# A change to a kernel

A Trainium2 kernel in raw Bass. Each change is traced through the code before it is run; then its result is given, and at the end why.

## The inputs

From the reference program:

~~~python
kernel_name = 'mk_recurrent_d1_jaxref_r4_177763'
_drawn_inputs = setup_inputs
def setup_inputs(seed: int=0):
    np.random.seed(seed)
    _w = jnp.asarray
    def _L0_attn_setup():
        import jax, jax.numpy as jnp
        import numpy as np
        D_INNER = 512
        D_STATE = 16
        DT_RANK = 128
        BATCH = 2
        SEQLEN = 512
        key = jax.random.key(seed)
        ks = jax.random.split(key, 5)
        x = jax.random.normal(ks[0], (BATCH, SEQLEN, D_INNER), dtype=jnp.float32)
        x_proj_w = jax.random.normal(ks[1], (DT_RANK + 2 * D_STATE, D_INNER), dtype=jnp.float32) * (1.0 / np.sqrt(D_INNER))
        dt_proj_w = jax.random.normal(ks[2], (D_INNER, DT_RANK), dtype=jnp.float32) * (1.0 / np.sqrt(DT_RANK))
        dt_proj_b = jax.random.normal(ks[3], (D_INNER,), dtype=jnp.float32) * 0.1
        a_init = jnp.broadcast_to(jnp.arange(1, D_STATE + 1, dtype=jnp.float32)[None, :], (D_INNER, D_STATE))
        A_log = jnp.log(a_init)
        D_param = jnp.ones((D_INNER,), dtype=jnp.float32)
        return {'x': x, 'x_proj_w': x_proj_w, 'dt_proj_w': dt_proj_w, 'dt_proj_b': dt_proj_b, 'A_log': A_log, 'D_param': D_param}
    _L0_attn_in = _L0_attn_setup()
    def _L0_ffn_setup():
        import jax, jax.numpy as jnp
        import numpy as np
        N, S, D = (8, 512, 512)
        O = 512
        E = 8
        K = 2
        key = jax.random.key(seed)
        ks = jax.random.split(key, 5)
        scale_in = 1.0 / np.sqrt(D)
        x = jax.random.normal(ks[0], (N, S, D), dtype=jnp.float32)
        gate_w = jax.random.uniform(ks[1], (D, E), dtype=jnp.float32, minval=-scale_in, maxval=scale_in)
        gate_b = jax.random.uniform(ks[2], (E,), dtype=jnp.float32, minval=-scale_in, maxval=scale_in)
        expert_w = jax.random.uniform(ks[3], (E, D, O), dtype=jnp.float32, minval=-scale_in, maxval=scale_in)
        expert_b = jax.random.uniform(ks[4], (E, O), dtype=jnp.float32, minval=-scale_in, maxval=scale_in)
        return {'x': x, 'gate_w': gate_w, 'gate_b': gate_b, 'expert_w': expert_w, 'expert_b': expert_b}
    _L0_ffn_in = _L0_ffn_setup()
    _d = {'L0_attn_x': _L0_attn_in['x'], 'L0_attn_x_proj_w': _L0_attn_in['x_proj_w'], 'L0_attn_dt_proj_w': _L0_attn_in['dt_proj_w'], 'L0_attn_dt_proj_b': _L0_attn_in['dt_proj_b'], 'L0_attn_A_log': _L0_attn_in['A_log'], 'L0_attn_D_param': _L0_attn_in['D_param'], 'L0_ffn_gate_w': _L0_ffn_in['gate_w'], 'L0_ffn_gate_b': _L0_ffn_in['gate_b'], 'L0_ffn_expert_w': _L0_ffn_in['expert_w'], 'L0_ffn_expert_b': _L0_ffn_in['expert_b']}
    _x0 = _d['L0_attn_x']
    _d['L0_attn_x'] = jax.random.normal(jax.random.fold_in(jax.random.key(seed), 1), (16, 512, 512), dtype=_x0.dtype)
    del _x0
    return _d
def setup_inputs(seed=0):
    import zlib
    import numpy as np
    out = dict(_drawn_inputs(seed))
    spreads = {'L0_attn_D_param': (1.0, 0.2)}
    factors = {}
    for name, (base, spread) in spreads.items():
        noise = np.random.default_rng([zlib.crc32(name.encode()), seed]).standard_normal(out[name].shape)
        drawn = base * np.exp(spread * noise) if base else spread * noise
        out[name] = jnp.asarray(drawn.astype(out[name].dtype))
    for name, factor in factors.items():
        out[name] = (out[name] * factor).astype(out[name].dtype)
    return out
~~~

## The kernel

This version passes the check below. Parts that the changes do not touch are left out, as marked.

~~~python
from contextlib import ExitStack
import concourse.bass as bass
from concourse import mybir
ALU = mybir.AluOpType
ACT = mybir.ActivationFunctionType
F32 = mybir.dt.float32
F32R = mybir.dt.float32r
U32 = mybir.dt.uint32
# ... lines 9 to 28 stand in the diff
    B, T, D = x.shape
    R = dw.shape[0]
    N = alog.shape[2]
    E = gw.shape[1]
    DT, TT = D // P, T // P
    UNITS = DT * N
    NQ = N // QUAD
    GROUPS = E * TT
    ADDS = (E - 1) * TT
    PROJ = R + 2 * N + E
    GROUP_AT = {EXPERTS_FROM + (g * 9) // 5: g for g in range(GROUPS)}
    ctx = ExitStack()
    with ctx:
        def sb(name, shape, dt=F32):
            return ctx.enter_context(nc.sbuf_tensor(name, shape, dt))
        def psum(name, shape):
            return ctx.enter_context(nc.psum_tensor(name, shape, F32))
        def sem(name):
            return ctx.enter_context(nc.semaphore(name))
        w_parts = nc.dram_tensor("w_parts", (E, P, 2 * DT * D), F32, kind="Internal").ap()
        bc_dram = nc.dram_tensor("bc_rows", (B, 2 * N * T), F32, kind="Internal").ap()
        scan_ps = psum("scan_ps", [P, DA_BANKS, T])
        y_ps = psum("y_ps", [P, 2, TT, P])
        exp_ps = psum("exp_ps", [P, 2, D])
        proj_ps = psum("proj_ps", [P, T])
        ident = sb("ident", [P, P])
        xwg_sb = sb("xwg_sb", [P, DT, R + 2 * N + E])
        dw_sb = sb("dw_sb", [P, D])
        db_sb = sb("db_sb", [P, DT])
# ... lines 58 to 64 stand in the diff
        iota = sb("iota", [P, E])
        w_sb = sb("w_sb", [P, 2, 2, DT, D], F32R)
        xn = sb("xn", [P, TT, D])
        stats = sb("stats", [P, TT, 6])
        mv = sb("mv", [P, TT, 2])
# ... lines 70 to 75 stand in the diff
        dun = sb("dun", [P, T])
        bc_row = sb("bc_row", [2 * N, T])
        b_sb = sb("b_sb", [P, N, T])
        c_sb = sb("c_sb", [P, N, T])
        delta = sb("delta", [P, 2, T])
        u_sb = sb("u_sb", [P, 2, T])
        pad = sb("pad", [P, 1])
# ... lines 83 to 89 stand in the diff
        topf = sb("topf", [P, TT, 8])
# ... lines 91 to 98 stand in the diff
        x_in = sem("x_in")
        w_in = [sem("w_in0"), sem("w_in1")]
        b_in = [sem(f"b_in{q}") for q in range(NQ)]
        c_in = [sem(f"c_in{q}") for q in range(NQ)]
# ... lines 103 to 109 left out
        bn_done = sem("bn_done")
        ln_act = sem("ln_act")
        xn_ready = sem("xn_ready")
        proj_done = sem("proj_done")
# ... lines 114 to 122 stand in the diff
        da_ready = sem("da_ready")
        dbx_ready = sem("dbx_ready")
# ... lines 125 to 130 stand in the diff
        eb_step = sem("eb_step")
        w_raw = [sem("w_raw0"), sem("w_raw1")]
        wh_done = sem("wh_done")
        wl_done = sem("wl_done")
        w_kept = [sem("w_kept0"), sem("w_kept1")]
        e_done = sem("e_done")
        e_used = sem("e_used")
        e_added = sem("e_added")
        sig_step = sem("sig_step")
        sig_ready = sem("sig_ready")
        g_ready = sem("g_ready")
        sg_done = sem("sg_done")
        out_sum = sem("out_sum")
        def from_start(count):
            return max(count, 0) if isinstance(count, int) else count
        def is_last(b):
            return isinstance(b, int) and b == B - 1
        def is_first(b):
            return isinstance(b, int) and b == 0
        def step_no(b, name):
            if b is None:
                return LEAD_STEPS.index(name)
            order = [s for s in ORDER if s[0] != "N"] if is_last(b) else ORDER
            return b * len(ORDER) + (len(LEAD_STEPS) + order.index(name))
        def t_copied(b, dt):
            if isinstance(b, int) and b == 0:
                return step_no(None, f"NT{dt}") + 1
# ... lines 158 to 163 stand in the diff
            body(1, 1)
            with eng.Fori(1, B // 2 - 1) as i:
                body(i * 2, 0)
                body(i * 2 + 1, 1)
            body(B - 2, 0)
            body(B - 1, 1)
        @block.sync
        def _(sp):
            def load_x(b):
                sp.dma_start(xn[:], x[bass.ds(b, 1)].rearrange("a (t p) d -> p (a t) d", p=P)).then_inc(x_in, 16)
            def send_bc(b, no):
                sp.wait_ge(proj_used, no + 1)
                sp.dma_start(bc_dram[bass.ds(b, 1), :].rearrange("a (r t) -> (a r) t", t=T),
                             bc_row[:]).then_inc(bc_out, 16)
            def load_bc(b, q, which):
                dst, s, base = (b_sb, b_in, 0) if which == "b" else (c_sb, c_in, N * T)
                src = bc_dram[bass.ds(b, 1), base + q * QUAD * T:base + (q + 1) * QUAD * T]
                src = src.rearrange("a f -> (a f)").partition_broadcast(P)
                sp.dma_start(dst[:, q * QUAD:(q + 1) * QUAD, :].rearrange("p n t -> p (n t)"),
                             src).then_inc(s[q], 16)
            def load_w(e):
                sp.dma_start(w_sb[:, e % 2].rearrange("p h c o -> p (h c o)").bitcast(F32), w_parts[e]).then_inc(w_in[e % 2], 16)
            def load_raw(e):
                for c in range(DT):
                    sp.wait_ge(wl_done, from_start(e * DT + c - 1))
                    sp.dma_start(xo[:, c % 2], ew[e, c * P:(c + 1) * P, :]).then_inc(w_raw[c % 2], 16)
            def keep_parts(e):
                sp.wait_ge(wl_done, (e + 1) * DT)
                sp.dma_start(w_parts[e], w_sb[:, e % 2].rearrange("p h c o -> p (h c o)").bitcast(F32)).then_inc(w_kept[e % 2], 16)
            load_x(0)
            for dst, src in ((xwg_sb[:, :, 0:R + 2 * N], xw.rearrange("(c k) r -> k c r", k=P)), (dw_sb[:], dw),
# ... lines 195 to 198 left out
                sp.dma_start(dst, src).then_inc(w_const, 16)
            sp.wait_ge(proj_done, step_no(None, "NT3") + 1)
            load_x(1)
            send_bc(0, step_no(None, "NS"))
            sp.wait_ge(bc_out, 16)
# ... lines 204 to 206 left out
            def load_xo(b, tt):
                sp.wait_ge(out_st[tt % 2], (b * 2 + tt // 2) * 16)
                sp.dma_start(xo[:, tt % 2], x[bass.ds(b, 1), tt * P:(tt + 1) * P, :].rearrange("a p d -> (a p) d")
                             ).then_inc(xo_in[tt % 2], 16)
            def store(b, tt):
                sp.wait_ge(out_sum, b * TT + tt + 1)
                sp.dma_start(out[bass.ds(b, 1), tt * P:(tt + 1) * P, :].rearrange("a p d -> (a p) d"),
                             xo[:, tt % 2]).then_inc(out_st[tt % 2], 16)
            def batch(b, par):
# ... lines 216 to 220 left out
                else:
                    for tt in range(2):
                        load_xo(b - 1, tt)
                    for e in range(2, E):
                        sp.wait_ge(e_done, b * GROUPS + (e - 1) * TT)
# ... lines 226 to 232 left out
                                store(b - 1, tt)
                        if e == 6 and not is_last(b):
# ... lines 235 to 250 stand in the diff
                    load_x(b + 2)
                send_bc(b + 1, step_no(b, "NS"))
            over_batches(sp, batch)
            for tt in range(2):
                load_xo(B - 1, tt)
            for tt in range(2):
                store(B - 1, tt)
                load_xo(B - 1, tt + 2)
            for tt in range(2, TT):
                store(B - 1, tt)
            for tt in range(2):
                sp.wait_ge(out_st[tt], B * 2 * 16)
        @block.gpsimd
        def _(pool):
            nc.gpsimd.memset(ident[:], 0.0).then_inc(const_p, 1)
# ... lines 266 to 268 left out
            pool.wait_ge(const_p, 2 + E)
            nc.gpsimd.affine_select(out=ident[:], in_=ident[:], compare_op=ALU.not_equal, fill=1.0,
                                    base=0, pattern=[[-1, P]], channel_multiplier=1).then_inc(const_p, 1)
            for half_no in range(2):
                pool.wait_ge(const_p, 3 + E + half_no)
# ... lines 274 to 276 left out
            def dbx_quad(b, j):
                dt, q = j // NQ, j % NQ
                if q == 0:
                    pool.wait_ge(u_ready, b * DT + dt + 1)
                if dt == 0:
                    pool.wait_ge(b_in[q], (b + 1) * 16)
                pool.wait_ge(scanned, from_start((b * DT * NQ + j - 1) * QUAD))
# ... lines 284 to 293 stand in the diff
                nc.gpsimd.tensor_tensor(xo[:, tt % 2], xo[:, tt % 2], s_sb[:, tt], ALU.add).then_inc(out_sum, 1)
            def batch(b, par):
                for j in range(DT * NQ):
                    dbx_quad(b, j)
                    if not is_first(b):
# ... lines 299 to 307 stand in the diff
                add_x(B - 1, tt)
        @block.scalar
        def _(act):
            def ln_root(b):
                act.wait_ge(bn_done, b * 8 + 3)
# ... lines 313 to 318 stand in the diff
                    act.wait_ge(u_ready, b * DT)
                    act.wait_ge(xd_ready, b * DT)
                    act.wait_ge(xl_ready, b * DT)
                nc.scalar.activation(xT[:, dt, :], proj_ps[:], ACT.Copy).then_inc(proj_used, 1)
            def split_x(b, dt):
                act.wait_ge(proj_used, t_copied(b, dt))
                act.wait_ge(e_done, b * GROUPS)
                act.wait_ge(xl_ready, from_start((b - 1) * DT + dt + 1))
                nc.scalar.activation(xh[:, dt, :], xT[:, dt, :], ACT.Copy).then_inc(xh_ready, 1)
            def copy_tok(b, pair, no):
                act.wait_ge(proj_done, no + 1)
                act.wait_ge(half_ready, b)
                nc.scalar.activation(tok[:, 2 * pair:2 * pair + 2, :],
                                     proj_ps[:, 0:2 * PROJ].rearrange("p (t r) -> p t r", r=PROJ),
                                     ACT.Copy).then_inc(proj_used, 1)
            def copy_dun(no):
                act.wait_ge(proj_done, no + 1)
                nc.scalar.activation(dun[:], proj_ps[:], ACT.Copy).then_inc(proj_used, 1)
            def copy_bc(b, no):
                act.wait_ge(proj_done, no + 1)
                act.wait_ge(bc_out, b * 16)
                nc.scalar.activation(bc_row[:], proj_ps[0:2 * N, :], ACT.Copy).then_inc(proj_used, 1)
            def softplus(b, dt, no):
                k = b * DT + dt
                act.wait_ge(proj_done, no + 1)
# ... lines 344 to 352 stand in the diff
                nc.scalar.activation(exp_part, exp_part, ACT.Ln, bias=1.0).then_inc(sp_ready, 1)
            def times_d(b, dt):
                act.wait_ge(proj_used, t_copied(b, dt))
                act.wait_ge(xd_used, b * DT + dt)
                nc.scalar.activation(xD[:], xT[:, dt, :], ACT.Copy,
                                     scale=dpar_sb[:, dt:dt + 1]).then_inc(xd_ready, 1)
            def da_unit(b, par, j):
# ... lines 360 to 372 stand in the diff
                e, tt = g // TT, g % TT
                G = b * GROUPS + g
                act.wait_ge(e_done, G + 1)
# ... lines 376 to 407 stand in the diff
                copy_t(0, dt, step_no(None, f"NT{dt}"))
            for pair in range(2):
                copy_tok(0, pair, step_no(None, f"NX{pair}"))
            copy_dun(step_no(None, "NR"))
            copy_bc(0, step_no(None, "NS"))
            softplus(0, 0, step_no(None, "NZ0"))
            act.wait_ge(a_ready, 1)
            def batch(b, par):
                nxt = not is_last(b)
# ... lines 417 to 422 stand in the diff
                        if name[:2] == "NT":
                            copy_t(b + 1, int(name[2]), no)
                        elif name[:2] == "NX":
                            copy_tok(b + 1, int(name[2]), no)
                        elif name == "NR":
                            copy_dun(no)
                        elif name == "NS":
                            copy_bc(b + 1, no)
                        elif name == "NZ0":
                            softplus(b + 1, 0, no)
                        elif name[0] == "Z":
                            softplus(b, int(name[1]), no)
                    if j == 0:
# ... lines 436 to 445 stand in the diff
                    if j == Y_AT and not is_first(b):
                        copy_y(b - 1, DT - 1)
                    if j % N == 12 and j >= N:
                        copy_y(b, j // N - 1)
                    if not is_first(b) and SIG_AT <= j < SIG_AT + 6:
# ... lines 451 to 459 stand in the diff
                    sigmoid(B - 1, pair, part)
        @block.vector
        def _(dve):
            def ln_stats(b, tt):
                dve.wait_ge(x_in, (b + 1) * 16)
                nc.vector.bn_stats(stats[:, tt, :], xn[:, tt, :]).then_inc(bn_done if tt == TT - 1 else bn_part, 1)
            def ln_var(b):
                dve.wait_ge(bn_part, (b + 1) * (TT - 1))
                dve.wait_ge(bn_done, b * 8 + 1)
                nc.vector.memset(pad[:], 0.0)
                for tt in range(TT):
                    last = nc.vector.bn_aggr(mv[:, tt, :], stats[:, tt, :])
                last.then_inc(bn_done, 1)
                dve.wait_ge(bn_done, b * 8 + 2)
                nc.vector.tensor_scalar(vpe[:], mv[:, :, 1], LN_EPS, None, ALU.add).then_inc(bn_done, 1)
            def ln_newton(b):
                dve.wait_ge(ln_act, b * 2 + 2)
                c = b * 8 + 3
                nc.vector.tensor_tensor(newt[:], rstd[:], rstd[:], ALU.mult).then_inc(bn_done, 1)
                dve.wait_ge(bn_done, c + 1)
                nc.vector.tensor_tensor(newt[:], newt[:], vpe[:], ALU.mult).then_inc(bn_done, 1)
                dve.wait_ge(bn_done, c + 2)
                nc.vector.tensor_scalar(newt[:], newt[:], -0.5, 1.5, ALU.mult, ALU.add).then_inc(bn_done, 1)
# ... lines 483 to 503 stand in the diff
            def split_x(b, dt):
                dve.wait_ge(xh_ready, b * DT + dt + 1)
                nc.vector.tensor_tensor(xl[:, dt, :], xT[:, dt, :], xh[:, dt, :].bitcast(F32),
                                        ALU.subtract).then_inc(xl_ready, 1)
            def split_w(e, c):
                dve.wait_ge(w_raw[c % 2], (e * (DT // 2) + c // 2 + 1) * 16)
                if c == 0:
                    dve.wait_ge(e_done, from_start((e - 1) * TT))
                    dve.wait_ge(w_kept[e % 2], e // 2 * 16)
                high = w_sb[:, e % 2, 0, c, :]
                nc.vector.tensor_copy(high, xo[:, c % 2]).then_inc(wh_done, 1)
                dve.wait_ge(wh_done, e * DT + c + 1)
                nc.vector.tensor_tensor(w_sb[:, e % 2, 1, c, :], xo[:, c % 2], high.bitcast(F32),
                                        ALU.subtract).then_inc(wl_done, 1)
            GATE_CHAIN = 5
            def gate(b, par, no):
                dve.wait_ge(proj_used, no + 1)
                c = b * GATE_CHAIN
                nc.vector.tensor_tensor(logit[:], tok[:, :, R + 2 * N:],
                                        gb_sb[:].unsqueeze(1).to_broadcast([P, TT, E]), ALU.add).then_inc(gate_step, 1)
                dve.wait_ge(gate_step, c + 1)
                nc.vector.memset(pad[:], 0.0)
                for tt in range(TT):
                    last = nc.vector.max(top[:, tt, :], logit[:, tt, :])
                last.then_inc(gate_step, 1)
                dve.wait_ge(gate_step, c + 2)
                nc.vector.memset(pad[:], 0.0)
                for tt in range(TT):
                    last = nc.vector.max_index(topi[:, tt, :], top[:, tt, :], logit[:, tt, :])
                last.then_inc(gate_step, 1)
# ... lines 534 to 536 left out
                for tt in range(TT):
                    for s in range(2):
                        last = nc.vector.tensor_scalar(hot[:, s, tt, :], iota[:], topf[:, tt, s:s + 1], 0.5,
                                                       ALU.is_equal, ALU.mult)
                last.then_inc(gate_step, 1)
                dve.wait_ge(gate_step, c + 5)
                dve.wait_ge(e_used, from_start((b - 1) * GROUPS))
                nc.vector.tensor_tensor(half[:, par], hot[:, 0], hot[:, 1], ALU.add).then_inc(half_ready, 1)
            def scan(b, j):
                u = b * UNITS + j
                dve.wait_ge(da_ready, u + 1)
# ... lines 548 to 554 stand in the diff
                u = b * UNITS + j
# ... lines 556 to 580 stand in the diff
            nc.vector.tensor_copy(pick[:], pick_f[:]).then_inc(eb_step, 1)
            nc.vector.memset(eb_sb[:].bitcast(F32), 0.0).then_inc(eb_step, 1)
            dve.wait_ge(eb_step, 2)
            dve.wait_ge(w_const, 9 * 16)
            for lo in (0, 32):
                nc.vector.tensor_copy(eb_sb[lo:lo + E, :], s_sb[lo:lo + E, 0, :]).then_inc(eb_step, 1)
            dve.wait_ge(eb_step, 4)
# ... lines 588 to 594 stand in the diff
                    scan(b, j)
                    if nxt:
                        if j in (15, 16):
                            ln_stats(b + 1, 2 * (j - 15))
                            ln_stats(b + 1, 2 * (j - 15) + 1)
                        if j == 17:
# ... lines 601 to 609 stand in the diff
                        if j == 5:
                            for c in range(DT):
                                split_w(0, c)
                        if j >= 10 and (j - 3) % 7 < DT and (j - 3) // 7 < E:
                            split_w((j - 3) // 7, (j - 3) % 7)
                    name = STEPS.get(j - GATE_LAG)
                    if name == "NX1" and nxt:
# ... lines 617 to 638 stand in the diff
        def _(pe):
            def bank_free(no):
                pe.wait_ge(proj_used, no)
# ... lines 642 to 649 stand in the diff
                last.then_inc(proj_done, 1)
            def x_proj_gate(pair, no):
                bank_free(no)
                for tt in (2 * pair, 2 * pair + 1):
                    for c in range(DT):
                        last = nc.tensor.matmul(proj_ps[:, (tt % 2) * PROJ:(tt % 2 + 1) * PROJ],
                                                xT[:, c, tt * P:(tt + 1) * P], xwg_sb[:, c, :],
                                                start=(c == 0), stop=(c == DT - 1))
                last.then_inc(proj_done, 1)
            def turn_tok(lo, hi, no):
                bank_free(no)
                for tt in range(TT):
                    last = nc.tensor.matmul(proj_ps[0:hi - lo, tt * P:(tt + 1) * P], tok[:, tt, lo:hi],
                                            ident[:], start=True, stop=True, is_transpose=True)
                last.then_inc(proj_done, 1)
            def dt_proj(dt, no):
                bank_free(no)
                nc.tensor.matmul(proj_ps[:], dw_sb[:, dt * P:(dt + 1) * P], dun[:],
                                 start=True, stop=True).then_inc(proj_done, 1)
            def expert(b, g):
                e, tt = g // TT, g % TT
                if g == 0:
                    pe.wait_ge(xl_ready, (b + 1) * DT)
                if tt == 0 and is_first(b):
# ... lines 674 to 680 stand in the diff
                    high, low = xh[:, c, tt * P:(tt + 1) * P], xl[:, c, tt * P:(tt + 1) * P]
                    nc.tensor.matmul(dst, high, w_high[:, c, :], start=(c == 0), stop=False)
                    nc.tensor.matmul(dst, high, w_low[:, c, :], start=False, stop=False)
                    nc.tensor.matmul(dst, low, w_high[:, c, :], start=False, stop=False)
                nc.tensor.matmul(dst, pick[:, e:e + 1].to_broadcast([EB_ROWS, P]), eb_sb[:],
                                 start=False, stop=True).then_inc(e_done, 1)
            def add_y(b, j):
                dt, n = j // N, j % N
                k = b * DT + dt
# ... lines 690 to 699 stand in the diff
                    pe.wait_ge(xd_ready, k + 1)
                    for tt in range(TT):
                        last = nc.tensor.matmul(y[:, tt, :], xD[:, tt * P:(tt + 1) * P], ident[:],
# ... lines 703 to 708 stand in the diff
                elif name[:2] == "NX":
                    x_proj_gate(int(name[2]), no)
                elif name == "NR":
                    turn_tok(0, R, no)
                elif name == "NS":
                    turn_tok(R, R + 2 * N, no)
                elif name == "NZ0":
                    dt_proj(0, no)
            pe.wait_ge(const_p, 5 + E)
# ... lines 718 to 722 left out
            def batch(b, par):
                for j in range(UNITS):
                    name = STEPS.get(j)
                    if name and name[0] == "N":
                        if not is_last(b):
                            steps_for(name, b + 1, step_no(b, name))
                    elif name:
# ... lines 730 to 737 stand in the diff
    import numpy as np
    import concourse.bacc as bacc
# ... lines 740 to 746 left out
    arrays = {
        "x": lay(L0_attn_x),
        "xw": lay(np.asarray(L0_attn_x_proj_w).T),
        "dw": lay(np.asarray(L0_attn_dt_proj_w).T),
# ... lines 751 to 753 left out
        "gw": lay(L0_ffn_gate_w),
        "gb": lay(np.asarray(L0_ffn_gate_b).reshape(1, -1)),
# ... lines 756 to 762 stand in the diff
    build(nc, *args, out)
    r = run_bass_kernel_spmd(nc, [{f"in_{n}": a for n, a in arrays.items()}], core_ids=[0])
    return r.results[0]["out"]
~~~

## The check

Each version is built for the chip and then run in the instruction-level simulator with its race detector on. The run must end, and the outputs must be finite and agree with the reference within bounds. A version can fail by a data race, a semaphore race, a deadlock, NaN or inf, wrong values, a read of memory that it has not written, or a refusal by the build. The simulator fills memory that was never written with NaN and refuses most reads of bytes that still belong to an earlier tile. The race detector takes semaphore waits and drains, with what follows from them, as order. Queue order serves between TensorE's matmuls and transposes, except in the row-tile case below; on another engine it does not order a compute instruction's write after an earlier compute instruction's read, whatever the distance. It also counts as data races, when nothing orders them, two engines on one PSUM bank and 32-partition quadrant, reads included; two matmuls from different row tiles of one tiling mode into one bank and quadrant; and two Pool instructions in which different Q7 cores both read or both write the same 16 partitions, the cores being counted from each operand's start partition. A wait on an engine's compute instruction covers its earlier compute instructions. Most reads of SBUF or PSUM bytes last written under another tensor's name are refused, padding included.

## Change 1, to the kernel above

~~~diff
--- before.py
+++ after.py
@@ -9,20 +9,22 @@
 P = 128
 LN_EPS = 1e-5
 DA_BANKS = 3
-P_SLOTS = 6
+D_SLOTS = 4
 QUAD = 4
-STEPS = {2: "Z1", 18: "Z2", 34: "Z3", 38: "NT0", 40: "NT1", 42: "NT2", 44: "NT3", 45: "NX0", 47: "NX1",
+STEPS = {2: "Z1", 18: "Z2", 31: "Z3", 38: "NT0", 40: "NT1", 42: "NT2", 44: "NT3", 45: "NX0", 47: "NX1",
          49: "NR", 50: "NS", 52: "NZ0"}
 ACT_LAG = 7
+RELU_LAG = 6
+ADD_LAG = 5
 DVE_LAG = 6
 XD_AT = 11
-XD_ADD_AT = 2
+XD_ADD_AT = 1
 GATE_LAG = 6
-EXPERTS_FROM = 4
-Y_AT = 7
-SIG_AT = 7
+EXPERTS_FROM = 5
+Y_AT = 12
+SIG_AT = 4
 G_AT = 2
-TIMES_G_AT = (10, 11, 12, 14)
+TIMES_G_AT = (14, 15, 16, 17)
 LEAD_STEPS = ["NT0", "NT1", "NT2", "NT3", "NX0", "NX1", "NR", "NS", "NZ0"]
 ORDER = list(STEPS.values())
 def build(nc, x, xw, dw, db, alog, dpar, gw, gb, ew, eb, out):
@@ -58,7 +60,7 @@
         a_sb = sb("a_sb", [P, DT, N])
         dpar_sb = sb("dpar_sb", [P, DT])
         gb_sb = sb("gb_sb", [P, E])
-        EB_ROWS = 32 + E
+        EB_ROWS = P
         eb_sb = sb("eb_sb", [EB_ROWS, D], F32R)
         pick_f = sb("pick_f", [EB_ROWS, E])
         pick = sb("pick", [EB_ROWS, E], F32R)
@@ -70,6 +72,7 @@
         vpe = sb("vpe", [P, TT])
         rstd = sb("rstd", [P, TT])
         newt = sb("newt", [P, TT])
+        shift = sb("shift", [P, TT])
         xT = sb("xT", [P, DT, T])
         xh = sb("xh", [P, DT, T], F32R)
         xl = sb("xl", [P, DT, T], F32R)
@@ -83,7 +86,9 @@
         xD = sb("xD", [P, T])
         tok = sb("tok", [P, TT, R + 2 * N + E])
         dbx = sb("dbx", [P, 2, QUAD, T])
-        p_sb = sb("p_sb", [P, P_SLOTS, T])
+        p_sb = sb("p_sb", [P, D_SLOTS, T])
+        h_sb = sb("h_sb", [P, 2, 2, T])
+        pp_sb = sb("pp_sb", [P, 2, 2, T])
         logit = sb("logit", [P, TT, E])
         top = sb("top", [P, TT, 8])
         topi = sb("topi", [P, TT, 8], U32)
@@ -91,8 +96,7 @@
         hot = sb("hot", [P, 2, TT, E])
         half = sb("half", [P, 2, TT, E])
         acc = sb("acc", [P, TT, D])
-        relu = sb("relu", [P, 2, D])
-        sig = relu
+        sig = sb("sig", [P, TT, D])
         s_sb = sb("s_sb", [P, TT, D])
         xo = sb("xo", [P, 2, D])
         w_const = sem("w_const")
@@ -114,9 +118,9 @@
         proj_used = sem("proj_used")
         sp_step = sem("sp_step")
         sp_ready = sem("sp_ready")
+        sp_max = sem("sp_max")
         xd_ready = sem("xd_ready")
         xd_used = sem("xd_used")
-        delta_ready = sem("delta_ready")
         u_ready = sem("u_ready")
         gate_step = sem("gate_step")
         half_ready = sem("half_ready")
@@ -125,6 +129,8 @@
         scanned = sem("scanned")
         p_ready = sem("p_ready")
         p_used = sem("p_used")
+        pp_ready = sem("pp_ready")
+        pp_used = sem("pp_used")
         y_used = sem("y_used")
         xh_ready = sem("xh_ready")
         xl_ready = sem("xl_ready")
@@ -158,6 +164,12 @@
             return step_no(b - 1, f"NT{dt}") + 1
         def back(j, ring):
             return ring if j >= ring else j + UNITS - max(i for i in range(UNITS) if i % ring == j)
+        def on_dve(j):
+            return j % QUAD < 2
+        def dve_no(b, j):
+            return b * (UNITS // 2) + (j // QUAD) * 2 + j % QUAD
+        def quad_no(b, q):
+            return b * (UNITS // QUAD) + q
         block = ctx.enter_context(nc.Block())
         def over_batches(eng, body):
             body(0, 0)
@@ -235,16 +247,27 @@
                             more_input(b)
                 if not is_last(b):
                     sp.wait_ge(bc_out, (b + 2) * 16)
-                    for q in range(NQ):
-                        sp.wait_ge(dbx_ready, b * DT * NQ + (DT - 1) * NQ + q + 1)
-                        load_bc(b + 1, q, "b")
-                        sp.wait_ge(p_ready, b * UNITS + (DT - 1) * N + (q + 1) * QUAD)
-                        load_bc(b + 1, q, "c")
-                    for e in range(2):
-                        sp.wait_ge(e_done, (b + 1) * GROUPS - (1 - e) * TT)
-                        if is_first(b):
-                            sp.wait_ge(w_kept[e], E // 2 * 16)
-                        load_w(e)
+                    next_b(b, 0)
+                    next_b(b, 1)
+                    next_w(b, 0)
+                    next_b(b, 2)
+                    next_c(b, 0)
+                    next_b(b, 3)
+                    next_w(b, 1)
+                    next_c(b, 1)
+                    next_c(b, 2)
+                    next_c(b, 3)
+            def next_b(b, q):
+                sp.wait_ge(dbx_ready, b * DT * NQ + (DT - 1) * NQ + q + 1)
+                load_bc(b + 1, q, "b")
+            def next_c(b, q):
+                sp.wait_ge(pp_ready, quad_no(b, (DT - 1) * NQ + q) + 1)
+                load_bc(b + 1, q, "c")
+            def next_w(b, e):
+                sp.wait_ge(e_done, (b + 1) * GROUPS - (1 - e) * TT)
+                if is_first(b):
+                    sp.wait_ge(w_kept[e], E // 2 * 16)
+                load_w(e)
             def more_input(b):
                 if not (isinstance(b, int) and b == B - 2):
                     sp.wait_ge(proj_done, step_no(b, "NT3") + 1)
@@ -284,10 +307,20 @@
                 nc.gpsimd.tensor_tensor(dbx[:, j % 2], b_sb[:, q * QUAD:(q + 1) * QUAD, :],
                                         u_sb[:, dt % 2, :].unsqueeze(1).to_broadcast([P, QUAD, T]),
                                         ALU.mult).then_inc(dbx_ready, 1)
+            def times_c_pair(b, q):
+                no = quad_no(b, q)
+                if q < NQ:
+                    pool.wait_ge(c_in[q], (b + 1) * 16)
+                pool.wait_ge(scanned, (no + 1) * QUAD)
+                pool.wait_ge(p_ready, dve_no(b, q * QUAD + 1) + 1)
+                pool.wait_ge(pp_used, from_start(no - 1))
+                n = (q % NQ) * QUAD + 2
+                nc.gpsimd.tensor_tensor(pp_sb[:, q % 2], h_sb[:, q % 2], c_sb[:, n:n + 2, :],
+                                        ALU.mult).then_inc(pp_ready, 1)
             def gate_value(b, tt):
                 if tt % 2 == 0:
                     pool.wait_ge(sig_ready, b * 2 + tt // 2 + 1)
-                nc.gpsimd.tensor_tensor(acc[:, tt], acc[:, tt], sig[:, tt % 2], ALU.mult).then_inc(g_ready, 1)
+                nc.gpsimd.tensor_tensor(sig[:, tt], acc[:, tt], sig[:, tt], ALU.mult).then_inc(g_ready, 1)
             def add_x(b, tt):
                 pool.wait_ge(sg_done, b * TT + tt + 1)
                 pool.wait_ge(xo_in[tt % 2], (b * 2 + tt // 2 + 1) * 16)
@@ -299,9 +332,16 @@
                         if j in (G_AT, G_AT + 1):
                             gate_value(b - 1, 2 * (j - G_AT))
                             gate_value(b - 1, 2 * (j - G_AT) + 1)
-                        if G_AT + 2 <= j < G_AT + 2 + TT:
-                            add_x(b - 1, j - G_AT - 2)
+                    if j >= 2:
+                        times_c_pair(b, j - 2)
+                    elif not is_first(b):
+                        times_c_pair(b - 1, j - 2 + DT * NQ)
+                    if not is_first(b):
+                        if G_AT + 3 <= j < G_AT + 3 + TT:
+                            add_x(b - 1, j - G_AT - 3)
             over_batches(pool, batch)
+            for q in (DT * NQ - 2, DT * NQ - 1):
+                times_c_pair(B - 1, q)
             for tt in range(TT):
                 gate_value(B - 1, tt)
             for tt in range(TT):
@@ -313,6 +353,10 @@
                 nc.scalar.activation(rstd[:], vpe[:], ACT.Ln).then_inc(ln_act, 1)
                 act.wait_ge(ln_act, b * 2 + 1)
                 nc.scalar.activation(rstd[:], rstd[:], ACT.Exp, scale=-0.5).then_inc(ln_act, 1)
+            def ln_apply(b, tt):
+                act.wait_ge(bn_done, (b + 1) * 8)
+                nc.scalar.activation(xn[:, tt, :], xn[:, tt, :], ACT.Identity, scale=rstd[:, tt:tt + 1],
+                                     bias=shift[:, tt:tt + 1]).then_inc(xn_ready, 1)
             def copy_t(b, dt, no):
                 act.wait_ge(proj_done, no + 1)
                 if dt == 0:
@@ -344,9 +388,9 @@
                 act.wait_ge(da_ready, from_start((k - 1) * N))
                 act.wait_ge(dbx_ready, from_start((k - 1) * NQ))
                 bias = db_sb[:, dt:dt + 1]
-                exp_part, max_part = u_sb[:, dt % 2, :], delta[:, dt % 2, :]
+                exp_part = u_sb[:, dt % 2, :]
                 nc.scalar.activation(exp_part, proj_ps[:], ACT.Abs, bias=bias).then_inc(sp_step, 1)
-                nc.scalar.activation(max_part, proj_ps[:], ACT.Relu, bias=bias).then_inc(proj_used, 1)
+                nc.scalar.activation(proj_ps[:], proj_ps[:], ACT.Relu, bias=bias).then_inc(sp_max, 1)
                 act.wait_ge(sp_step, k * 2 + 1)
                 nc.scalar.activation(exp_part, exp_part, ACT.Exp, scale=-1.0).then_inc(sp_step, 1)
                 act.wait_ge(sp_step, k * 2 + 2)
@@ -360,13 +404,19 @@
                 dt, n = j // N, j % N
                 u = b * UNITS + j
                 if n == 0:
-                    act.wait_ge(delta_ready, b * DT + dt + 1)
-                act.wait_ge(p_ready, from_start(u - back(j, DA_BANKS) + 1))
+                    act.wait_ge(u_ready, b * DT + dt + 1)
+                r = back(j, DA_BANKS)
+                before, of = (j - r, b) if j >= r else (j - r + UNITS, b - 1)
+                if on_dve(before):
+                    act.wait_ge(p_ready, from_start(dve_no(of, before) + 1))
+                else:
+                    act.wait_ge(scanned, from_start(u - r + 1))
                 nc.scalar.activation(scan_ps[:, j % DA_BANKS, :], delta[:, dt % 2, :], ACT.Exp,
                                      scale=a_sb[:, dt, n:n + 1]).then_inc(da_ready, 1)
             def copy_y(b, dt):
                 k = b * DT + dt
-                act.wait_ge(p_used, (k + 1) * N)
+                act.wait_ge(p_used, (k + 1) * (N // 2))
+                act.wait_ge(pp_used, (k + 1) * NQ)
                 act.wait_ge(out_sum, b * TT)
                 nc.scalar.activation(s_sb[:, :, dt * P:(dt + 1) * P], y_ps[:, dt % 2], ACT.Copy).then_inc(y_used, 1)
             def expert_relu(b, par, g):
@@ -376,32 +426,32 @@
                 if g == 0:
                     act.wait_ge(half_ready, b + 1)
                 if e == 0:
-                    act.wait_ge(sg_done, from_start((b - 1) * TT + tt + 1))
+                    act.wait_ge(g_ready, from_start((b - 1) * TT + tt + 1))
                     dst = acc[:, tt]
                 else:
-                    a = b * ADDS + g - TT
-                    act.wait_ge(e_added, from_start(a - 1))
-                    act.wait_ge(g_ready, b * TT)
-                    dst = relu[:, g % 2]
+                    dst = exp_ps[:, g % 2]
                 nc.scalar.activation(dst, exp_ps[:, g % 2], ACT.Relu,
                                      scale=half[:, par, tt, e:e + 1]).then_inc(e_used, 1)
             def sigmoid(b, pair, part):
                 c = (b * 2 + pair) * 2
                 src = acc[:, 2 * pair:2 * pair + 2]
+                part_of = sig[:, 2 * pair:2 * pair + 2]
                 if part == 0:
                     act.wait_ge(e_added, (b + 1) * ADDS)
-                    act.wait_ge(g_ready, b * TT + 2 * pair)
-                    nc.scalar.activation(sig[:], src, ACT.Exp, scale=-1.0).then_inc(sig_step, 1)
+                    act.wait_ge(sg_done, b * TT)
+                    nc.scalar.activation(part_of, src, ACT.Exp, scale=-1.0).then_inc(sig_step, 1)
                 if part == 1:
                     act.wait_ge(sig_step, c + 1)
-                    nc.scalar.activation(sig[:], sig[:], ACT.Ln, bias=1.0).then_inc(sig_step, 1)
+                    nc.scalar.activation(part_of, part_of, ACT.Ln, bias=1.0).then_inc(sig_step, 1)
                 if part == 2:
                     act.wait_ge(sig_step, c + 2)
-                    nc.scalar.activation(sig[:], sig[:], ACT.Exp, scale=-1.0).then_inc(sig_ready, 1)
+                    nc.scalar.activation(part_of, part_of, ACT.Exp, scale=-1.0).then_inc(sig_ready, 1)
             act.add_instruction(mybir.InstLoadActFuncSet(
                 name=nc.get_next_instruction_name(), act_func_set_id=6,
                 engine=mybir.EngineType.Activation))
             ln_root(0)
+            for tt in range(TT):
+                ln_apply(0, tt)
             act.wait_ge(w_const, 9 * 16)
             nc.scalar.activation(a_sb[:], a_sb[:], ACT.Exp).then_inc(a_exp, 1)
             for dt in range(DT):
@@ -417,6 +467,9 @@
                 for j in range(UNITS):
                     if j == 20 and nxt:
                         ln_root(b + 1)
+                    if j in (26, 28) and nxt:
+                        ln_apply(b + 1, j - 26)
+                        ln_apply(b + 1, j - 25)
                     name = STEPS.get(j - ACT_LAG + 1)
                     if name and (nxt or name[0] != "N"):
                         no = step_no(b, name)
@@ -436,10 +489,10 @@
                         times_d(b, 0)
                     if j % N == XD_AT and j // N < DT - 1:
                         times_d(b, j // N + 1)
-                    if j - ACT_LAG in GROUP_AT:
-                        expert_relu(b, par, GROUP_AT[j - ACT_LAG])
-                    if j - ACT_LAG + UNITS in GROUP_AT and not is_first(b):
-                        expert_relu(b - 1, 1 - par, GROUP_AT[j - ACT_LAG + UNITS])
+                    if j - RELU_LAG in GROUP_AT:
+                        expert_relu(b, par, GROUP_AT[j - RELU_LAG])
+                    if j - RELU_LAG + UNITS in GROUP_AT and not is_first(b):
+                        expert_relu(b - 1, 1 - par, GROUP_AT[j - RELU_LAG + UNITS])
                     if j == 2:
                         for dt in range(DT):
                             split_x(b, dt)
@@ -451,9 +504,9 @@
                         sigmoid(b - 1, (j - SIG_AT) // 3, (j - SIG_AT) % 3)
                     da_unit(b, par, j)
             over_batches(act, batch)
-            for j in range(ACT_LAG):
-                if j - ACT_LAG + UNITS in GROUP_AT:
-                    expert_relu(B - 1, 1, GROUP_AT[j - ACT_LAG + UNITS])
+            for j in range(RELU_LAG):
+                if j - RELU_LAG + UNITS in GROUP_AT:
+                    expert_relu(B - 1, 1, GROUP_AT[j - RELU_LAG + UNITS])
             copy_y(B - 1, DT - 1)
             for pair in range(2):
                 for part in range(3):
@@ -483,21 +536,17 @@
                 dve.wait_ge(bn_done, c + 3)
                 nc.vector.tensor_tensor(rstd[:], rstd[:], newt[:], ALU.mult).then_inc(bn_done, 1)
                 dve.wait_ge(bn_done, c + 4)
-            def ln_apply(b, tt):
-                inst = nc.vector.tensor_scalar(xn[:, tt, :], xn[:, tt, :], mv[:, tt, 0:1], rstd[:, tt:tt + 1],
-                                               ALU.subtract, ALU.mult)
-                if tt == TT - 1:
-                    inst.then_inc(bn_done, 1)
-                else:
-                    inst.then_inc(xn_ready, 1)
-            def delta_u(b, dt):
+                nc.vector.scalar_tensor_tensor(shift[:], mv[:, :, 0], -1.0, rstd[:], ALU.mult,
+                                               ALU.mult).then_inc(bn_done, 1)
+            def delta_u(b, dt, no):
                 k = b * DT + dt
                 dve.wait_ge(sp_ready, k + 1)
                 dve.wait_ge(proj_used, t_copied(b, dt))
                 dve.wait_ge(da_ready, from_start((k - 1) * N))
-                nc.vector.tensor_tensor(delta[:, dt % 2, :], delta[:, dt % 2, :], u_sb[:, dt % 2, :],
-                                        ALU.add).then_inc(delta_ready, 1)
-                dve.wait_ge(delta_ready, k + 1)
+                dve.wait_ge(sp_max, k + 1)
+                nc.vector.tensor_tensor(delta[:, dt % 2, :], proj_ps[:], u_sb[:, dt % 2, :],
+                                        ALU.add).then_inc(proj_used, 1)
+                dve.wait_ge(proj_used, no + 1)
                 dve.wait_ge(dbx_ready, from_start((k - 1) * NQ))
                 nc.vector.tensor_tensor(u_sb[:, dt % 2, :], delta[:, dt % 2, :], xT[:, dt, :],
                                         ALU.mult).then_inc(u_ready, 1)
@@ -548,7 +597,12 @@
                 if j % QUAD == 0:
                     dve.wait_ge(dbx_ready, b * DT * NQ + j // QUAD + 1)
                 bank = scan_ps[:, j % DA_BANKS, :]
-                nc.vector.tensor_tensor_scan(bank, bank, dbx[:, (j // QUAD) % 2, j % QUAD, :], 0.0,
+                state = bank
+                if not on_dve(j):
+                    no = quad_no(b, j // QUAD)
+                    dve.wait_ge(pp_ready, from_start(no - 1))
+                    state = h_sb[:, (j // QUAD) % 2, j % QUAD - 2, :]
+                nc.vector.tensor_tensor_scan(state, bank, dbx[:, (j // QUAD) % 2, j % QUAD, :], 0.0,
                                              ALU.mult, ALU.add).then_inc(scanned, 1)
             def times_c(b, j):
                 dt, n = j // N, j % N
@@ -556,25 +610,25 @@
                 dve.wait_ge(scanned, u + 1)
                 if dt == 0 and n % QUAD == 0:
                     dve.wait_ge(c_in[n // QUAD], (b + 1) * 16)
-                dve.wait_ge(p_used, from_start(u - back(j, P_SLOTS) + 1))
-                nc.vector.tensor_tensor(p_sb[:, j % P_SLOTS, :], scan_ps[:, j % DA_BANKS, :], c_sb[:, n, :],
+                no = dve_no(b, j)
+                slot = dve_no(0, j) % D_SLOTS
+                dve.wait_ge(p_used, from_start(no - D_SLOTS + 1))
+                nc.vector.tensor_tensor(p_sb[:, slot, :], scan_ps[:, j % DA_BANKS, :], c_sb[:, n, :],
                                         ALU.mult).then_inc(p_ready, 1)
             def expert_add(b, g):
                 tt = g % TT
                 a = b * ADDS + g - TT
                 dve.wait_ge(e_used, b * GROUPS + g + 1)
                 dve.wait_ge(e_added, from_start(a - TT + 1))
-                nc.vector.tensor_tensor(acc[:, tt], acc[:, tt], relu[:, g % 2], ALU.add).then_inc(e_added, 1)
+                nc.vector.tensor_tensor(acc[:, tt], acc[:, tt], exp_ps[:, g % 2], ALU.add).then_inc(e_added, 1)
             def times_g(b, tt):
                 dve.wait_ge(y_used, (b + 1) * DT)
                 dve.wait_ge(g_ready, b * TT + tt + 1)
-                nc.vector.tensor_tensor(s_sb[:, tt], s_sb[:, tt], acc[:, tt], ALU.mult).then_inc(sg_done, 1)
+                nc.vector.tensor_tensor(s_sb[:, tt], s_sb[:, tt], sig[:, tt], ALU.mult).then_inc(sg_done, 1)
             for tt in range(TT):
                 ln_stats(0, tt)
             ln_var(0)
             ln_newton(0)
-            for tt in range(TT):
-                ln_apply(0, tt)
             dve.wait_ge(a_exp, 1)
             nc.vector.tensor_scalar(a_sb[:], a_sb[:], -1.0, None, ALU.mult).then_inc(a_ready, 1)
             dve.wait_ge(const_p, 5 + E)
@@ -588,7 +642,7 @@
             nc.vector.tensor_tensor(eb_sb[32:32 + E, :], s_sb[32:32 + E, 0, :], eb_sb[32:32 + E, :].bitcast(F32),
                                     ALU.subtract).then_inc(eb_step, 1)
             gate(0, 0, step_no(None, "NX1"))
-            delta_u(0, 0)
+            delta_u(0, 0, step_no(None, "NZ0"))
             def batch(b, par):
                 nxt = not is_last(b)
                 for j in range(UNITS):
@@ -601,9 +655,6 @@
                             ln_var(b + 1)
                         if j == 21:
                             ln_newton(b + 1)
-                        if j in (22, 24):
-                            ln_apply(b + 1, j - 22)
-                            ln_apply(b + 1, j - 21)
                     if j in (1, 2, 3, 4):
                         split_x(b, j - 1)
                     if is_first(b):
@@ -617,22 +668,21 @@
                         gate(b + 1, 1 - par, step_no(b, name))
                     name = STEPS.get(j - DVE_LAG)
                     if name and name[0] == "Z":
-                        delta_u(b, int(name[1]))
+                        delta_u(b, int(name[1]), step_no(b, name))
                     if name == "NZ0" and nxt:
-                        delta_u(b + 1, 0)
-                    if j - DVE_LAG + UNITS in GROUP_AT and not is_first(b):
-                        expert_add(b - 1, GROUP_AT[j - DVE_LAG + UNITS])
-                    if j - DVE_LAG in GROUP_AT and GROUP_AT[j - DVE_LAG] >= TT:
-                        expert_add(b, GROUP_AT[j - DVE_LAG])
+                        delta_u(b + 1, 0, step_no(b, name))
+                    if j - ADD_LAG + UNITS in GROUP_AT and not is_first(b):
+                        expert_add(b - 1, GROUP_AT[j - ADD_LAG + UNITS])
+                    if j - ADD_LAG in GROUP_AT and GROUP_AT[j - ADD_LAG] >= TT:
+                        expert_add(b, GROUP_AT[j - ADD_LAG])
                     if not is_first(b) and j in TIMES_G_AT:
                         times_g(b - 1, TIMES_G_AT.index(j))
-                    if j >= 1:
+                    if j >= 1 and on_dve(j - 1):
                         times_c(b, j - 1)
-                times_c(b, UNITS - 1)
             over_batches(dve, batch)
-            for j in range(DVE_LAG):
-                if j - DVE_LAG + UNITS in GROUP_AT:
-                    expert_add(B - 1, GROUP_AT[j - DVE_LAG + UNITS])
+            for j in range(ADD_LAG):
+                if j - ADD_LAG + UNITS in GROUP_AT:
+                    expert_add(B - 1, GROUP_AT[j - ADD_LAG + UNITS])
             for tt in range(TT):
                 times_g(B - 1, tt)
         @block.tensor
@@ -642,8 +692,7 @@
             def turn_x(b, dt, no):
                 bank_free(no)
                 if dt == 0:
-                    pe.wait_ge(bn_done, (b + 1) * 8)
-                    pe.wait_ge(xn_ready, (b + 1) * (TT - 1))
+                    pe.wait_ge(xn_ready, (b + 1) * TT)
                 for tt in range(TT):
                     last = nc.tensor.matmul(proj_ps[:, tt * P:(tt + 1) * P], xn[:, tt, dt * P:(dt + 1) * P],
                                             ident[:], start=True, stop=True, is_transpose=True)
@@ -674,7 +723,11 @@
                     pe.wait_ge(wl_done, (e + 1) * DT)
                 elif tt == 0:
                     pe.wait_ge(w_in[e % 2], ((b - 1) * (E // 2) + e // 2 + 1) * 16)
-                pe.wait_ge(e_used, from_start(b * GROUPS + g - 1))
+                old, of = (g - 2, b) if g >= 2 else (g - 2 + GROUPS, b - 1)
+                if old < TT:
+                    pe.wait_ge(e_used, of * GROUPS + old + 1)
+                else:
+                    pe.wait_ge(e_added, from_start(of * ADDS + old - TT + 1))
                 dst = exp_ps[:, g % 2]
                 w_high, w_low = w_sb[:, e % 2, 0], w_sb[:, e % 2, 1]
                 for c in range(DT):
@@ -690,10 +743,11 @@
                 y = y_ps[:, dt % 2]
                 if n == 0:
                     pe.wait_ge(y_used, from_start(k - 1))
-                pe.wait_ge(p_ready, b * UNITS + j + 1)
+                pe.wait_ge(p_ready, dve_no(b, j) + 1)
+                slot = dve_no(0, j) % D_SLOTS
                 for tt in range(TT):
-                    last = nc.tensor.matmul(y[:, tt, :], p_sb[:, j % P_SLOTS, tt * P:(tt + 1) * P], ident[:],
-                                            start=(n == 0 and tt == 0), stop=(n == N - 1), is_transpose=True,
+                    last = nc.tensor.matmul(y[:, tt, :], p_sb[:, slot, tt * P:(tt + 1) * P], ident[:],
+                                            start=(n == 0 and tt == 0), stop=False, is_transpose=True,
                                             skip_group_check=True)
                 last.then_inc(p_used, 1)
                 if n == XD_ADD_AT:
@@ -703,6 +757,15 @@
                                                 start=False, stop=False, is_transpose=True,
                                                 skip_group_check=True)
                     last.then_inc(xd_used, 1)
+            def add_y_pair(b, q):
+                y = y_ps[:, (q // NQ) % 2]
+                pe.wait_ge(pp_ready, quad_no(b, q) + 1)
+                for i in range(2):
+                    for tt in range(TT):
+                        last = nc.tensor.matmul(y[:, tt, :], pp_sb[:, q % 2, i, tt * P:(tt + 1) * P], ident[:],
+                                                start=False, stop=(q % NQ == NQ - 1 and i == 1), is_transpose=True,
+                                                skip_group_check=True)
+                last.then_inc(pp_used, 1)
             def steps_for(name, b, no):
                 if name[:2] == "NT":
                     turn_x(b, int(name[2]), no)
@@ -730,8 +793,17 @@
                         dt_proj(int(name[1]), step_no(b, name))
                     if j in GROUP_AT:
                         expert(b, GROUP_AT[j])
-                    add_y(b, j)
+                    if on_dve(j):
+                        add_y(b, j)
+                    if j % QUAD == 2:
+                        q = j // QUAD - 2
+                        if q >= 0:
+                            add_y_pair(b, q)
+                        elif not is_first(b):
+                            add_y_pair(b - 1, q + DT * NQ)
             over_batches(pe, batch)
+            for q in (DT * NQ - 2, DT * NQ - 1):
+                add_y_pair(B - 1, q)
 _SHAPES = {"out": (16, 512, 512)}
 def kernel(L0_attn_x, L0_attn_x_proj_w, L0_attn_dt_proj_w, L0_attn_dt_proj_b, L0_attn_A_log, L0_attn_D_param,
            L0_ffn_gate_w, L0_ffn_gate_b, L0_ffn_expert_w, L0_ffn_expert_b):
@@ -756,7 +828,7 @@
         "ew": lay(L0_ffn_expert_w),
         "eb": lay(L0_ffn_expert_b),
     }
-    nc = bacc.Bacc("TRN2", target_bir_lowering=False, num_devices=1)
+    nc = bacc.Bacc("TRN2", target_bir_lowering=False, num_devices=1, dynamic_dma_scratch_size=1024)
     args = [nc.dram_tensor(f"in_{n}", a.shape, mb.dt.from_np(a.dtype), kind="ExternalInput").ap()
             for n, a in arrays.items()]
     out = nc.dram_tensor("out", _SHAPES["out"], mb.dt.float32, kind="ExternalOutput").ap()
~~~

### Trace

1. Inventory in diff order.
   - Constants: `P_SLOTS` 6 becomes `D_SLOTS` 4. `RELU_LAG` 6 and `ADD_LAG` 5 are new. Z3 moves to 31, `EXPERTS_FROM` to 5, and `Y_AT`, `SIG_AT`, `TIMES_G_AT` and `XD_ADD_AT` move.
   - Tiles: `EB_ROWS` = 128; `shift`, `h_sb`, `pp_sb` and a separate `sig` are new; `relu` is gone.
   - Semaphores: `sp_max`, `pp_ready` and `pp_used` are new; `delta_ready` is gone.
   - Sync: `next_b`, `next_c` and `next_w` interleave loads. `next_c` waits on `pp_ready`.
   - Pool: `times_c_pair` multiplies two units of `h_sb` by `c_sb`; `gate_value` writes `sig`.
   - Scalar: `ln_apply` moves here; softplus Relu now works in place on `proj_ps`; `da_unit`, `copy_y`, `expert_relu` and `sigmoid` get new waits.
   - Vector: `shift`; `delta_u` reads `proj_ps`; `scan` writes `h_sb` for half the units; `times_c` does only the other half; `expert_add` reads `exp_ps`; `times_g` reads `sig`.
   - TensorE: `turn_x` waits on `xn_ready`, `expert` on `e_used` or `e_added`; `add_y_pair` is new.
   - Host: `dynamic_dma_scratch_size=1024`.

2. Space, bytes per partition.
   - Constants: ident 512, xwg 2688, dw 2048, db 16, a 256, dpar 16, gb 32, eb 2048, pick_f, pick and iota 96. That makes 7712.
   - w_sb 32768 gives 40480. xn 8192 gives 48672. stats, mv, vpe, rstd, newt and shift add 192: 48864.
   - xT, xh and xl 24576 give 73440. xD 2048, tok 2688, dun 2048 and bc_row 2048 give 82272.
   - b_sb and c_sb 65536 give 147808. delta, u_sb and pad 8196 give 156004. dbx 16384 gives 172388.
   - p_sb 8192, h_sb 8192 and pp_sb 8192 give 196964. Gate tiles 1024 give 197988.
   - acc, sig and s_sb 24576 give 222564. xo 4096 gives 226660.
   - The Trainium skill, in "SBUF — State Buffer", gives 224 KiB = 229376 active. Less the 1024 scratch that is 228352, leaving 1692. Small padding fits.

3. PSUM: scan 3 banks, y 2, exp 2, proj 1, so 8 as before. Pool operands (`h_sb`, `c_sb`, `pp_sb`, `acc`, `sig`) are all SBUF. `delta_u` and `expert_add` each have one PSUM input. `scan` reads one PSUM input and writes PSUM or SBUF. All are legal placements.

4. Can the half-and-half scan ring lose a bank? Unit j uses bank j%3. For j=3, r=3, `before`=0, on DVE: the wait is `p_ready` ≥ 1. For j=5, `before`=2, not on DVE: the wait is `scanned` ≥ 3, and scan 2 is the bank's last reader. For j=0 of batch 1, `back` gives 0+64-63=1 and `before`=63, so `scanned` ≥ 64. Each waits on the true last reader.

5. `h_sb` slots: quad 2 reuses slot 0. Scan of unit 10 waits `pp_ready` ≥ 1, so pair 0 has read it. `pp_sb` slot 0 at quad 2 waits `pp_used` ≥ 1. `p_sb`: dve number 4 waits `p_used` ≥ 1. At batch 1, dve number 32 gives slot 0 and waits ≥ 29, covering number 28. These hold.

6. `y_ps`: `add_y` with n=0, tt=0 clears the bits of its own bank. Pairs for the previous dt, at PE j=18 and 22, go to the other bank. The last pair of dt 0 is at PE j=22, and `copy_y(b,0)` at ACT j=28 waits `p_used` 8 and `pp_used` 4. PE needs `y_used` ≥ 1 at j=32. Does `copy_y(b,0)` hang on `out_sum` ≥ b*TT? The last `add_x` is at Pool j=8, behind `dbx_quad(b,8)` and `times_c_pair(b,6)`. These need 28 scans, and ACT has already issued da 0 to 27. `u_ready` for dt 2 comes from DVE j=24. No cycle.

7. Experts: group at t has its Relu at ACT t+6 before da t+6, and its add at DVE t+5 after scan t+5. Within a batch, the ring wait of ACT's da t+5 needs at most `times_c(t+2)`, done at DVE t+3. PE for g=6 waits `e_added` ≥ 1, since old=4. For g=2 it waits `e_used` ≥ 1, since old=0. `exp_ps` is read by DVE only after `e_used`, and, where DVE reads it, rewritten by PE only after `e_added`. Ordered.

8. `acc` in batch b is rewritten after `g_ready` of b-1, when Pool has read it; Pool in turn waited on `sig_ready`. `sig` is rewritten after `sg_done` ≥ b*TT. `xn` in place on ACT waits `bn_done` ≥ (b+1)*8. The chain is 1, 2, 3, then c+1 to c+4, then `shift` as 8; c=3 gives 4 to 7, then 8. That count matches.

9. `proj_ps` in softplus. The printed lines are consecutive:
   `nc.scalar.activation(exp_part, proj_ps[:], ACT.Abs, bias=bias).then_inc(sp_step, 1)`
   `nc.scalar.activation(proj_ps[:], proj_ps[:], ACT.Relu, bias=bias).then_inc(sp_max, 1)`
   `act.wait_ge(sp_step, k * 2 + 1)`
   Abs reads all 512 columns of the bank; Relu then writes the same 512. Before, Relu wrote `delta`, so the two instructions only shared a read. Is the new write ordered after the Abs read? For k=0, Abs raises `sp_step` to 1, but the wait for 1 stands behind the Relu. Nothing sits between the two. The earlier waits on `proj_done`, `da_ready` and `dbx_ready` order older work only.

10. Could queue order on ScalarE serve? The check states that outside TensorE it does not order a write after an earlier read. The Trainium skill, in "PSUM — Partial Sum Buffer", calls the ScalarE queue strict FIFO, but that concerns issue, and it states no completion order between an Abs read and the next write. The later wait on `sp_step` orders only Exp. So this pair is unordered in the first softplus, `softplus(0, 0, ...)` before the batches, and in every later one.

11. Remaining part of that handshake: DVE waits `sp_max` ≥ k+1 and `sp_ready` ≥ k+1, reads `proj_ps`, then raises `proj_used`; PE's `bank_free` waits for it. The mixed ACT and DVE increments of `proj_used` are serial because each needs the next `proj_done`. Cross-engine order is sound, so only the ACT pair is open.

12. `EB_ROWS` = 128: `eb_sb` is memset whole before its rows are copied. The fill of `pick_f` is in lines left out, so nothing is concluded there.

13. Weighing: build space fits with 1692 bytes, and no wait cycle was found. The values would be right if Relu follows Abs. The unordered in-place Relu over `proj_ps` right after Abs reads it is present on every schedule, from the first softplus on. The forecast is a data race on `proj_ps` between two ScalarE instructions.

Verdict before the run: it fails with a data race (chance of passing: 8 in 100).

### Result

The version deadlocked.

~~~text
DeadlockException: Deadlock detected!
simulate(): machine quiescent with 49 timeline(s) still parked — deadlock:
  core 0 I-203: parked on SemWait { wait: SyncWait { sync_type: semaphore, id: 158, ant_name: Some("out_sum"), wait_mode: sem_ge_imm, wait_value: Some(4), wait_reg: None }, receive_overhead_ns: 0 }
  core 0 I-2393: parked on SemWait { wait: SyncWait { sync_type: semaphore, id: 158, ant_name: Some("out_sum"), wait_mode: sem_ge_imm, wait_value: Some(4), wait_reg: None }, receive_overhead_ns: 8 }
  core 0 I-5275: parked on SemWait { wait: SyncWait { sync_type: semaphore, id: 134, ant_name: Some("da_ready"), wait_mode: sem_ge_imm, wait_value: Some(93), wait_reg: None }, receive_overhead_ns: 11 }
  core 0 I-890: parked on SemWait { wait: SyncWait { sync_type: semaphore, id: 140, ant_name: Some("pp_used"), wait_mode: sem_ge_imm, wait_value: Some(21), wait_reg: None }, receive_overhead_ns: 35 }
[cut]
~~~

## Trying a fix

The vector wait `da_ready` ≥ 93 is `scan(1, 28)`. ScalarE issues that unit at j = 28 after `copy_y(1, 0)`, whose wait is `out_sum` ≥ 1*TT = 4. The fourth addition is `add_x(0, 3)` at Pool j = 8, behind `times_c_pair(1, 6)`: quad 22, so `pp_used` ≥ 21. TensorE gives count 21 in `add_y_pair(1, 4)` at j = 26, after `expert(1, 12)`. That waits for `expert_add(1, 10)`, which stands after `scan(1, 28)` at vector j = 28: a cycle. The other `out_sum` wait fits `store(0, 3)`. The new pair ahead of `add_x` set it off. `add_x` needs nothing of the pair, so it should go first; its slot j stays, sparing the left-out loads. Step 9's unordered Abs read and Relu write also gets a wait.

~~~diff
--- before.py
+++ after.py
@@ -333,11 +333,11 @@
                             gate_value(b - 1, 2 * (j - G_AT))
                             gate_value(b - 1, 2 * (j - G_AT) + 1)
+                    if not is_first(b):
+                        if G_AT + 3 <= j < G_AT + 3 + TT:
+                            add_x(b - 1, j - G_AT - 3)
                     if j >= 2:
                         times_c_pair(b, j - 2)
                     elif not is_first(b):
                         times_c_pair(b - 1, j - 2 + DT * NQ)
-                    if not is_first(b):
-                        if G_AT + 3 <= j < G_AT + 3 + TT:
-                            add_x(b - 1, j - G_AT - 3)
             over_batches(pool, batch)
             for q in (DT * NQ - 2, DT * NQ - 1):
@@ -391,4 +391,5 @@
                 exp_part = u_sb[:, dt % 2, :]
                 nc.scalar.activation(exp_part, proj_ps[:], ACT.Abs, bias=bias).then_inc(sp_step, 1)
+                act.wait_ge(sp_step, k * 2 + 1)
                 nc.scalar.activation(proj_ps[:], proj_ps[:], ACT.Relu, bias=bias).then_inc(sp_max, 1)
                 act.wait_ge(sp_step, k * 2 + 1)
~~~

At Pool j = 8 `dbx_quad` needs only scans up to 27, already issued before `copy_y(1, 0)`; `add_x(0, 3)` then needs `times_g` of vector j = 17, so `out_sum` reaches 4 and unit 28 follows. Pairs 0 to 5 are done by then, enough for those scans. The early `sp_step` wait counts Abs, the odd increment, and cannot block. No space changes. The risk is the left-out load order of `xo` or a later fault that the deadlock hid. Chance of passing: 74 in 100.

The patched version passed the check.

The run confirms that putting `add_x` ahead of the pair cures the cycle; the patched version was not run on a chip. The added `sp_step` wait was not tested alone, so no run proves it necessary. The forecast's "needs only scans up to 27" is incomplete: `dbx_quad(1, 8)` also waits `u_ready` ≥ 7, met by `delta_u(1, 2)` at vector j = 24.

## Why change 1 failed

The deciding rule comes from the code: each engine meets its waits in program order, so an increment cannot arrive if it stands behind a wait that needs the waiter's own later work. Before the change Pool ran no pair and had no `pp_used` wait in front of `add_x`. A chip would hang too; the Trainium skill's "Debugging Trainium Hangs" names unsatisfiable semaphore waits as a cause (not run).

The trace in hindsight. Step 6 asked the right question and closed it wrongly with "No cycle." It followed `add_x` to `times_c_pair(b,6)` and counted 28 scans, but left out that function's `pool.wait_ge(pp_used, from_start(no - 1))`. Step 7 tried g=2 and g=6 for the reuse of `exp_ps`; it never asked where PE stands at g=12. Both links are in printed code, as is the order of `copy_y` before `da_unit`. Step 13's "no wait cycle was found" rests on this.

Steps 9, 10 and 13 forecast a race between the Abs read and the in-place Relu write of `proj_ps`. The result reported a deadlock instead, and the patched version waits between the two, so its pass does not show whether the check would have refused them. Whether a chip orders that pair is not settled either.

To carry over. When a change adds ring waits across engines at fixed lags, follow a buffer-reuse wait such as `out_sum` through every wait in front of its producer, including those on PE and DVE, at a middle trip until it either returns to the waiter or reaches finished work.
